# A change to a kernel

A Trainium2 kernel in raw Bass. Each change is traced through the code before it is run; then its result is given, and at the end why.

## The reference

~~~python
import numpy as np
import jax
import jax.numpy as jnp
def _softmax(x, axis=-1):
    return jax.nn.softmax(x, axis=axis)
def _gelu(x):
    return jax.nn.gelu(x, approximate=True)
def _silu(x):
    return jax.nn.silu(x)
def _sigmoid(x):
    return jax.nn.sigmoid(x)
def _layernorm(x, axis=-1, eps=1e-05):
    m = jnp.mean(x, axis=axis, keepdims=True)
    v = jnp.var(x, axis=axis, keepdims=True)
    return (x - m) / jnp.sqrt(v + eps)
def _scatter_add(tgt, idx, src, axis=0):
    return tgt.at[idx].add(src)
def _segment_sum(src, seg, n):
    return jax.ops.segment_sum(src, seg, n)
kernel_name = 'mk_cond_resid_d1_seqx_r2_f87d8e'
def setup_inputs(seed: int=0):
    np.random.seed(seed)
    _w = jnp.asarray
    def _rec_inputs():
        import jax
        import jax.numpy as jnp
        _rk = jax.random.key(seed)
        x = -7.109e-05 + 0.9999 * jax.random.normal(jax.random.fold_in(_rk, 1), (128, 128, 1024), jnp.float32)
        _lenS = 128 - jax.random.randint(jax.random.fold_in(_rk, 7), (128,), 0, max(1, 128 // 4) + 1, jnp.int32)
        _lenS2 = 128 - jax.random.randint(jax.random.fold_in(_rk, 8), (128,), 0, max(1, 128 // 4) + 1, jnp.int32)
        itok_B_0_7 = jax.random.randint(jax.random.fold_in(_rk, 11), (128,), 0, 8, jnp.int32)
        return (x, itok_B_0_7)
    x, itok_B_0_7 = _rec_inputs()
    def _L0_cond_setup():
        import jax, jax.numpy as jnp
        import numpy as np
        B, C, D, T, N_SUBJECTS = (128, 128, 128, 1024, 8)
        key = jax.random.key(seed)
        kx, ks, kw = jax.random.split(key, 3)
        x = jax.random.normal(kx, (B, C, T), dtype=jnp.float32)
        subjects = jax.random.randint(ks, (B,), 0, N_SUBJECTS, dtype=jnp.int64)
        weights = jax.random.normal(kw, (N_SUBJECTS, C, D), dtype=jnp.float32) * (1.0 / C ** 0.5)
        return {'x': x, 'subjects': subjects, 'weights': weights}
    _L0_cond_all = _L0_cond_setup()
    _L0_cond_in = {k: v for k, v in _L0_cond_all.items() if k in ('weights',)}
    del _L0_cond_all
    return {'x': x, 'itok_B_0_7': itok_B_0_7, 'L0_cond_weights': _L0_cond_in['weights']}
def reference(x, itok_B_0_7, L0_cond_weights):
    import jax
    import jax.numpy as jnp
    def _L0_cond_ref(x, subjects, weights):
        import jax, jax.numpy as jnp
        import numpy as np
        B, C, D, T, N_SUBJECTS = (128, 128, 128, 1024, 8)
        w = weights[subjects]
        out = jnp.einsum('bct,bcd->bdt', x, w)
        return out
    x = x + _L0_cond_ref(x, itok_B_0_7, L0_cond_weights)
    return x
_drawn_inputs = setup_inputs
def setup_inputs(seed=0):
    import zlib
    import numpy as np
    out = dict(_drawn_inputs(seed))
    spreads = {}
    factors = {}
    for name, (base, spread) in spreads.items():
        noise = np.random.default_rng([zlib.crc32(name.encode()), seed]).standard_normal(out[name].shape)
        drawn = base * np.exp(spread * noise) if base else spread * noise
        out[name] = jnp.asarray(drawn.astype(out[name].dtype))
    for name, factor in factors.items():
        out[name] = (out[name] * factor).astype(out[name].dtype)
    return out
~~~

## The kernel

This version passes the check below.

~~~python
import numpy as np
import concourse.bass as bass
from concourse import mybir
from contextlib import ExitStack
PSUM_BANK_COLS = 512
DMA_INC = 16
SLOTS = 8
PAIR = 2
PICK_AHEAD = 4
PRODUCTS = 2
LAST = 4
def subject_residual_kernel(nc, x, subjects, weights, out):
    f32, i32 = mybir.dt.float32, mybir.dt.int32
    B, C, T = x.shape
    S, _, D = weights.shape
    assert C == D == nc.NUM_PARTITIONS
    H, R = C // 2, 2
    TILES = B // 2
    LAPS, REST = divmod(TILES, SLOTS)
    assert REST == 0 and SLOTS % PRODUCTS == 0 and SLOTS >= 2 * PICK_AHEAD and PICK_AHEAD > PRODUCTS
    PAIRS, PAIR_SLOTS = TILES // PAIR, SLOTS // PAIR
    assert SLOTS % PAIR == 0 and LAST % PAIR == 0
    BANKS = T // PSUM_BANK_COLS
    SINGLE = (*range(PAIR), *range(TILES - LAST, TILES))
    SUBJECT_ROWS = 16
    def stores(pairs, place):
        return sum(PAIR if (pair * PAIR_SLOTS + place) * PAIR in SINGLE else 1 for pair in range(pairs))
    LOW, HIGH = slice(0, H), slice(H, C)
    EVEN, ODD = slice(0, H), slice(H, D)
    EVENS, ODDS = slice(0, S, 2), slice(1, S, 2)
    add = mybir.AluOpType.add
    x_of_pair = x.rearrange("(n j a) (h r) t -> n (a h) j (r t)", j=PAIR, a=2, r=R)
    out_of_pair = out.rearrange("(n j a) (h r) t -> n (a h) j (r t)", j=PAIR, a=2, r=R)
    with ExitStack() as ctx:
        x_ring = ctx.enter_context(nc.sbuf_tensor("x_ring", [C, SLOTS, R, T], f32))
        weight_halves = ctx.enter_context(nc.sbuf_tensor("weight_halves", [C, S // 2, R, D], f32))
        weight_bank = ctx.enter_context(nc.sbuf_tensor("weight_bank", [C, S, R, D], f32))
        weight_ring = ctx.enter_context(nc.sbuf_tensor("weight_ring", [C, SLOTS, R, D], f32))
        eye = ctx.enter_context(nc.sbuf_tensor("eye", [C, H], f32))
        subject_row = ctx.enter_context(nc.sbuf_tensor("subject_row", [SUBJECT_ROWS, B], i32))
        product = [[ctx.enter_context(nc.psum_tensor(f"product{i}_{a}", [D, T], f32)) for a in range(2)]
                   for i in range(PRODUCTS)]
        subjects_in = ctx.enter_context(nc.semaphore("subjects_in"))
        clamped = ctx.enter_context(nc.semaphore("clamped"))
        weights_in = ctx.enter_context(nc.semaphore("weights_in"))
        eye_zero = ctx.enter_context(nc.semaphore("eye_zero"))
        eye_low = ctx.enter_context(nc.semaphore("eye_low"))
        eye_high = ctx.enter_context(nc.semaphore("eye_high"))
        bank_low = ctx.enter_context(nc.semaphore("bank_low"))
        eyes_added = ctx.enter_context(nc.semaphore("eyes_added"))
        bank_high = ctx.enter_context(nc.semaphore("bank_high"))
        x_in = [ctx.enter_context(nc.semaphore(f"x_in{s}")) for s in range(PAIR_SLOTS)]
        x_out = [ctx.enter_context(nc.semaphore(f"x_out{s}")) for s in range(PAIR_SLOTS)]
        picked = ctx.enter_context(nc.semaphore("picked"))
        multiplied = ctx.enter_context(nc.semaphore("multiplied"))
        summed = ctx.enter_context(nc.semaphore("summed"))
        copied = ctx.enter_context(nc.semaphore("copied"))
        block = ctx.enter_context(nc.Block())
        @block.sync
        def _(sp):
            sp.dma_start(weight_halves[:, :, :, :],
                         weights.rearrange("(i a) (h r) d -> (a h) i (r d)", a=2, r=R)).then_inc(weights_in, DMA_INC)
            for pair in range(PAIRS):
                lap, place = divmod(pair, PAIR_SLOTS)
                if lap:
                    sp.wait_ge(x_out[place], stores(lap, place) * DMA_INC)
                sp.dma_start(x_ring[:, place * PAIR:(place + 1) * PAIR, :, :], x_of_pair[pair]).then_inc(x_in[place], DMA_INC)
        @block.gpsimd
        def _(pool):
            pool.memset(eye[:, :], 0.0).then_inc(eye_zero, 1)
            pool.wait_ge(eye_zero, 1)
            for begin, made in ((0, eye_low), (H, eye_high)):
                half = slice(begin, begin + H)
                pool.affine_select(eye[half, :], eye[half, :], pattern=[[-1, H]], base=0, channel_multiplier=1,
                                   compare_op=mybir.AluOpType.not_equal, fill=1.0).then_inc(made, 1)
        @block.vector
        def _(dve):
            def bank(half, source, subjects_of):
                return dve.tensor_copy(
                    weight_bank[half, subjects_of, :, :].rearrange("h i r (q k) -> h i r q k", q=2),
                    weight_halves[source, :, :, :].rearrange("h i r (k q) -> h i r q k", q=2))
            def add_eye(half, row, columns):
                cells = weight_bank[half, :, row, columns]
                return dve.tensor_tensor(cells, cells, eye[half, :].rearrange("h (s k) -> h s k", s=1).broadcast_to(
                    (H, S, H)), add)
            def subjects_of(tile):
                _, numbers = nc.values_load_multi_w_load_instructions(
                    subject_row[0:1, tile * 2:(tile + PICK_AHEAD) * 2], engines=(mybir.EngineType.DVE,), min_val=0,
                    max_val=S - 1, skip_runtime_bounds_check_because="DVE has clamped subject_row to 0 .. S - 1")
                return numbers
            def pick(slot, numbers):
                for subject, half in zip(numbers, (LOW, HIGH)):
                    done = dve.tensor_copy(weight_ring[half, slot, :, :], weight_bank[half, bass.ds(subject, 1), :, :])
                return done
            def sums(tile, slot):
                low, high = product[slot % PRODUCTS]
                dve.wait_ge(multiplied, tile + 1)
                dve.tensor_tensor(x_ring[LOW, slot, 0, :], low[LOW, :], x_ring[LOW, slot, 0, :], add)
                dve.tensor_tensor(x_ring[HIGH, slot, 1, :], high[HIGH, :], x_ring[HIGH, slot, 1, :], add).then_inc(summed, 1)
            dve.sem_inc(summed, PRODUCTS)
            dve.wait_ge(subjects_in, DMA_INC)
            dve.tensor_scalar(subject_row[0:1, :], subject_row[0:1, :], 0, S - 1, mybir.AluOpType.max,
                              mybir.AluOpType.min).then_inc(clamped, 1)
            dve.wait_ge(weights_in, DMA_INC)
            bank(LOW, LOW, EVENS)
            bank(LOW, HIGH, ODDS).then_inc(bank_low, 1)
            dve.wait_ge(eye_low, 1)
            dve.wait_ge(bank_low, 1)
            add_eye(LOW, 1, ODD)
            dve.wait_ge(eye_high, 1)
            dve.wait_ge(bank_high, 1)
            add_eye(HIGH, 0, EVEN).then_inc(eyes_added, 1)
            dve.wait_ge(eyes_added, 1)
            dve.wait_ge(clamped, 1)
            numbers = subjects_of(0)
            for tile in range(PICK_AHEAD):
                pick(tile, numbers[tile * 2:tile * 2 + 2]).then_inc(picked, 1)
            for tile in range(TILES):
                sums(tile, tile % SLOTS)
                ahead = tile + PICK_AHEAD
                if ahead < TILES:
                    if ahead % PICK_AHEAD == 0:
                        numbers = subjects_of(ahead)
                    own = ahead % PICK_AHEAD * 2
                    pick(ahead % SLOTS, numbers[own:own + 2])
        @block.scalar
        def _(act):
            def bank(half, source, subjects_of):
                return act.copy(
                    weight_bank[half, subjects_of, :, :].rearrange("h i r (q k) -> h i r q k", q=2),
                    weight_halves[source, :, :, :].rearrange("h i r (k q) -> h i r q k", q=2))
            def cross(tile, slot):
                low, high = product[slot % PRODUCTS]
                act.wait_ge(multiplied, tile + 1)
                act.copy(x_ring[LOW, slot, 1, :], low[HIGH, :])
                act.copy(x_ring[HIGH, slot, 0, :], high[LOW, :]).then_inc(copied, 1)
            def whole(tile):
                act.wait_ge(copied, tile + (PRODUCTS + 1))
                act.wait_ge(summed, tile + (PRODUCTS + 1))
            act.dma_start(subject_row[:, :], subjects.rearrange("(one b) -> one b", one=1).broadcast_to(
                (SUBJECT_ROWS, B))).then_inc(subjects_in, DMA_INC)
            act.sem_inc(copied, PRODUCTS)
            act.wait_ge(weights_in, DMA_INC)
            bank(HIGH, LOW, EVENS)
            bank(HIGH, HIGH, ODDS).then_inc(bank_high, 1)
            for tile in range(TILES):
                slot = tile % SLOTS
                place, j = divmod(slot, PAIR)
                cross(tile, slot)
                if tile in SINGLE:
                    whole(tile)
                    act.dma_start(out_of_pair[tile // PAIR, :, j, :], x_ring[:, slot, :, :]).then_inc(x_out[place], DMA_INC)
                elif j == PAIR - 1:
                    whole(tile)
                    act.dma_start(out_of_pair[tile // PAIR], x_ring[:, place * PAIR:(place + 1) * PAIR, :, :]).then_inc(
                        x_out[place], DMA_INC)
            for place in reversed(range(PAIR_SLOTS)):
                act.wait_ge(x_out[place], DMA_INC * stores(LAPS, place))
        @block.tensor
        def _(pe):
            def multiply(tile, slot, landed):
                pe.wait_ge(summed, tile + 1)
                pe.wait_ge(copied, tile + 1)
                if slot % PAIR == 0:
                    pe.wait_ge(x_in[slot // PAIR], landed)
                for n in range(BANKS):
                    cols = slice(n * PSUM_BANK_COLS, (n + 1) * PSUM_BANK_COLS)
                    for r in range(R):
                        for a, half in enumerate((LOW, HIGH)):
                            last = pe.matmul(product[slot % PRODUCTS][a][:, cols], weight_ring[half, slot, r, :],
                                             x_ring[half, slot, r, cols], start=r == 0, stop=r == R - 1,
                                             tile_position=(a * H, 0))
                last.then_inc(multiplied, 1)
            pe.wait_ge(picked, PRODUCTS)
            with pe.Fori(0, LAPS) as lap:
                for slot in range(SLOTS):
                    multiply(lap * SLOTS + slot, slot, lap * DMA_INC + DMA_INC)
def kernel(x, itok_B_0_7, L0_cond_weights):
    import concourse.bacc as bacc
    from concourse.bass_utils import run_bass_kernel_spmd
    nc = bacc.Bacc("TRN2", target_bir_lowering=False, num_devices=1)
    arrays = {"x": np.ascontiguousarray(x), "subjects": np.ascontiguousarray(itok_B_0_7),
              "weights": np.ascontiguousarray(L0_cond_weights)}
    given = [nc.dram_tensor(name, a.shape, mybir.dt.from_np(a.dtype), kind="ExternalInput").ap()
             for name, a in arrays.items()]
    out = nc.dram_tensor("out", arrays["x"].shape, mybir.dt.float32, kind="ExternalOutput").ap()
    subject_residual_kernel(nc, *given, out)
    return run_bass_kernel_spmd(nc, [arrays], core_ids=[0]).results[0]["out"]
~~~

## The check

Each version is built for the chip and then run in the instruction-level simulator with its race detector on. The run must end, and the outputs must be finite and agree with the reference within bounds. A version can fail by a data race, a semaphore race, a deadlock, NaN or inf, wrong values, a read of memory that it has not written, or a refusal by the build. The simulator fills memory that was never written with NaN and refuses most reads of bytes that still belong to an earlier tile. The race detector takes semaphore waits and drains, with what follows from them, as order. Queue order serves between TensorE's matmuls and transposes, except in the row-tile case below; on another engine it does not order a compute instruction's write after an earlier compute instruction's read, whatever the distance. It also counts as data races, when nothing orders them, two engines on one PSUM bank and 32-partition quadrant, reads included; two matmuls from different row tiles of one tiling mode into one bank and quadrant; and two Pool instructions in which different Q7 cores both read or both write the same 16 partitions, the cores being counted from each operand's start partition. A wait on an engine's compute instruction covers its earlier compute instructions. Most reads of SBUF or PSUM bytes last written under another tensor's name are refused, padding included.

## Change 1, to the kernel above

~~~diff
--- before.py
+++ after.py
@@ -4,11 +4,11 @@
 from contextlib import ExitStack
 PSUM_BANK_COLS = 512
 DMA_INC = 16
-SLOTS = 8
-PAIR = 2
+SLOTS = 16
+PLACE = 4
+LOADS_AHEAD = 3
 PICK_AHEAD = 4
 PRODUCTS = 2
-LAST = 4
 def subject_residual_kernel(nc, x, subjects, weights, out):
     f32, i32 = mybir.dt.float32, mybir.dt.int32
     B, C, T = x.shape
@@ -16,21 +16,22 @@
     assert C == D == nc.NUM_PARTITIONS
     H, R = C // 2, 2
     TILES = B // 2
-    LAPS, REST = divmod(TILES, SLOTS)
-    assert REST == 0 and SLOTS % PRODUCTS == 0 and SLOTS >= 2 * PICK_AHEAD and PICK_AHEAD > PRODUCTS
-    PAIRS, PAIR_SLOTS = TILES // PAIR, SLOTS // PAIR
-    assert SLOTS % PAIR == 0 and LAST % PAIR == 0
+    LAPS = TILES // SLOTS
+    assert TILES % SLOTS == 0 and SLOTS % PLACE == 0 and SLOTS % PRODUCTS == 0 and PICK_AHEAD > PRODUCTS
+    PLACES = SLOTS // PLACE
+    LOADS = ((0, 2), (2, 2), *((tile, PLACE) for tile in range(PLACE, TILES - PLACE, PLACE)), (TILES - 4, 2), (TILES - 2, 2))
+    STORES = ((0, 1), (1, 1), (2, 2), (4, 2), (6, 2), *((tile, PLACE) for tile in range(2 * PLACE, TILES - PLACE, PLACE)),
+              *((tile, 1) for tile in range(TILES - PLACE, TILES)))
     BANKS = T // PSUM_BANK_COLS
-    SINGLE = (*range(PAIR), *range(TILES - LAST, TILES))
     SUBJECT_ROWS = 16
-    def stores(pairs, place):
-        return sum(PAIR if (pair * PAIR_SLOTS + place) * PAIR in SINGLE else 1 for pair in range(pairs))
+    def stores_before(tile, place):
+        return sum(first < tile and first // PLACE % PLACES == place for first, _ in STORES)
     LOW, HIGH = slice(0, H), slice(H, C)
     EVEN, ODD = slice(0, H), slice(H, D)
     EVENS, ODDS = slice(0, S, 2), slice(1, S, 2)
     add = mybir.AluOpType.add
-    x_of_pair = x.rearrange("(n j a) (h r) t -> n (a h) j (r t)", j=PAIR, a=2, r=R)
-    out_of_pair = out.rearrange("(n j a) (h r) t -> n (a h) j (r t)", j=PAIR, a=2, r=R)
+    x_of_tile = x.rearrange("(n a) (h r) t -> (a h) n (r t)", a=2, r=R)
+    out_of_tile = out.rearrange("(n a) (h r) t -> (a h) n (r t)", a=2, r=R)
     with ExitStack() as ctx:
         x_ring = ctx.enter_context(nc.sbuf_tensor("x_ring", [C, SLOTS, R, T], f32))
         weight_halves = ctx.enter_context(nc.sbuf_tensor("weight_halves", [C, S // 2, R, D], f32))
@@ -49,8 +50,10 @@
         bank_low = ctx.enter_context(nc.semaphore("bank_low"))
         eyes_added = ctx.enter_context(nc.semaphore("eyes_added"))
         bank_high = ctx.enter_context(nc.semaphore("bank_high"))
-        x_in = [ctx.enter_context(nc.semaphore(f"x_in{s}")) for s in range(PAIR_SLOTS)]
-        x_out = [ctx.enter_context(nc.semaphore(f"x_out{s}")) for s in range(PAIR_SLOTS)]
+        x_in = [ctx.enter_context(nc.semaphore(f"x_in{s}")) for s in range(PLACES)]
+        x_out = [ctx.enter_context(nc.semaphore(f"x_out{s}")) for s in range(PLACES)]
+        x_second = ctx.enter_context(nc.semaphore("x_second"))
+        x_last = ctx.enter_context(nc.semaphore("x_last"))
         picked = ctx.enter_context(nc.semaphore("picked"))
         multiplied = ctx.enter_context(nc.semaphore("multiplied"))
         summed = ctx.enter_context(nc.semaphore("summed"))
@@ -60,11 +63,18 @@
         def _(sp):
             sp.dma_start(weight_halves[:, :, :, :],
                          weights.rearrange("(i a) (h r) d -> (a h) i (r d)", a=2, r=R)).then_inc(weights_in, DMA_INC)
-            for pair in range(PAIRS):
-                lap, place = divmod(pair, PAIR_SLOTS)
-                if lap:
-                    sp.wait_ge(x_out[place], stores(lap, place) * DMA_INC)
-                sp.dma_start(x_ring[:, place * PAIR:(place + 1) * PAIR, :, :], x_of_pair[pair]).then_inc(x_in[place], DMA_INC)
+            for i, (tile, count) in enumerate(LOADS):
+                slot = tile % SLOTS
+                place = slot // PLACE
+                if tile >= SLOTS:
+                    sp.wait_ge(x_out[place], stores_before(tile - tile % PLACE, place) * DMA_INC)
+                elif i == LOADS_AHEAD:
+                    sp.wait_ge(x_in[0], DMA_INC)
+                elif i > LOADS_AHEAD:
+                    sp.wait_ge(x_second, DMA_INC)
+                landed = x_second if tile == 2 else x_last if tile == TILES - 2 else x_in[place]
+                sp.dma_start(x_ring[:, slot:slot + count, :, :].rearrange("p s r t -> p s (r t)"),
+                             x_of_tile[:, tile:tile + count, :]).then_inc(landed, DMA_INC)
         @block.gpsimd
         def _(pool):
             pool.memset(eye[:, :], 0.0).then_inc(eye_zero, 1)
@@ -95,6 +105,10 @@
             def sums(tile, slot):
                 low, high = product[slot % PRODUCTS]
                 dve.wait_ge(multiplied, tile + 1)
+                if tile + PRODUCTS == 2:
+                    dve.wait_ge(x_second, DMA_INC)
+                if tile + PRODUCTS == TILES - 2:
+                    dve.wait_ge(x_last, DMA_INC)
                 dve.tensor_tensor(x_ring[LOW, slot, 0, :], low[LOW, :], x_ring[LOW, slot, 0, :], add)
                 dve.tensor_tensor(x_ring[HIGH, slot, 1, :], high[HIGH, :], x_ring[HIGH, slot, 1, :], add).then_inc(summed, 1)
             dve.sem_inc(summed, PRODUCTS)
@@ -143,26 +157,23 @@
             act.wait_ge(weights_in, DMA_INC)
             bank(HIGH, LOW, EVENS)
             bank(HIGH, HIGH, ODDS).then_inc(bank_high, 1)
-            for tile in range(TILES):
-                slot = tile % SLOTS
-                place, j = divmod(slot, PAIR)
-                cross(tile, slot)
-                if tile in SINGLE:
-                    whole(tile)
-                    act.dma_start(out_of_pair[tile // PAIR, :, j, :], x_ring[:, slot, :, :]).then_inc(x_out[place], DMA_INC)
-                elif j == PAIR - 1:
-                    whole(tile)
-                    act.dma_start(out_of_pair[tile // PAIR], x_ring[:, place * PAIR:(place + 1) * PAIR, :, :]).then_inc(
-                        x_out[place], DMA_INC)
-            for place in reversed(range(PAIR_SLOTS)):
-                act.wait_ge(x_out[place], DMA_INC * stores(LAPS, place))
+            for first, count in STORES:
+                for tile in range(first, first + count):
+                    cross(tile, tile % SLOTS)
+                whole(first + count - 1)
+                slot = first % SLOTS
+                act.dma_start(out_of_tile[:, first:first + count, :],
+                              x_ring[:, slot:slot + count, :, :].rearrange("p s r t -> p s (r t)")).then_inc(
+                    x_out[slot // PLACE], DMA_INC)
+            for place in range(PLACES):
+                act.wait_ge(x_out[place], DMA_INC * stores_before(TILES, place))
         @block.tensor
         def _(pe):
             def multiply(tile, slot, landed):
                 pe.wait_ge(summed, tile + 1)
                 pe.wait_ge(copied, tile + 1)
-                if slot % PAIR == 0:
-                    pe.wait_ge(x_in[slot // PAIR], landed)
+                if slot % PLACE == 0:
+                    pe.wait_ge(x_in[slot // PLACE], landed)
                 for n in range(BANKS):
                     cols = slice(n * PSUM_BANK_COLS, (n + 1) * PSUM_BANK_COLS)
                     for r in range(R):
~~~

### Trace

1. Hunks in order.
 - Constants: SLOTS 8→16, PAIR→PLACE=4, new LOADS_AHEAD=3, LAST removed.
 - Shape block: LAPS=4, PLACES=4, tables LOADS and STORES, `stores_before`, and DRAM views `x_of_tile`/`out_of_tile` with the tile as the second axis.
 - Semaphores: x_in and x_out keep four members each; x_second and x_last are new.
 - SP: load loop over LOADS, with new waits on x_in[0] and x_second.
 - DVE: two waits inside `sums`.
 - ACT: store loop over STORES, final waits in forward order.
 - PE: x_in wait on every fourth slot; the body now has 16 slots.

2. Space and names. Per partition: x_ring 16·2·1024·4 = 131072 B, weight_ring 16384, weight_bank 8192, weight_halves 4096, eye 256, subject_row 512. The total is 160512 B, far below the roughly 208 KiB the Trainium skill gives as usable on its SBUF page. PSUM is unchanged: four [128,1024] fp32 tensors at two banks each, eight banks in all. No use of PAIR, PAIR_SLOTS, SINGLE or LAST remains in DVE, ACT or PE code. `TILES`, `PLACES` and `STORES` are defined before any call that needs them.

3. Views. In `x.rearrange("(n a) (h r) t -> (a h) n (r t)")` the stride of a is 128·1024 = 131072 elements and h has 64 steps of 2048, also 131072, so a and h merge. Tile n holds batches 2n and 2n+1, as the old `(n j a)` gave with n·2+j. A load has source [128,count,2048]; `x_ring[...].rearrange("p s r t -> p s (r t)")` gives the same shape, and r and t are adjacent in the ring. Count 1 gives [128,1,2048] on both sides. Every slot+count stays at or below 16. Shapes agree.

4. Coverage. LOADS is (0,2),(2,2),(4,4),(8,4),(12,4),(16,4)…(56,4),(60,2),(62,2): all 64 tiles once. STORES is (0,1),(1,1),(2,2),(4,2),(6,2),(8,4)…(56,4), then 60, 61, 62, 63 singly: all 64 once. No store crosses a place.

5. x_in counts against PE's `landed` = lap·16+16. x_in[0] gets one increment from each of tiles 0, 16, 32, 48; x_in[1] from 4, 20, 36, 52; x_in[2] from 8, 24, 40, 56; x_in[3] from 12, 28, 44, 60. Tiles 2 and 62 go to x_second and x_last instead. At lap 3, slot 12, PE wants 64 on x_in[3] and four loads give 64. The thresholds match.

6. Question: does PE read tile 2 before its load lands? PE has no wait on x_second. `multiply(2)` does `pe.wait_ge(summed, 3)`. Summed starts at PRODUCTS=2 and reaches 3 only by the increment at the end of `sums(0)`. There `tile + PRODUCTS == 2` holds, so `dve.wait_ge(x_second, DMA_INC)` comes before that increment. Tile 3 needs summed 4, after sums(1), later still. For tile 62, PE needs summed 63, the increment of sums(60), and 60+2 = 62 = TILES−2 triggers the x_last wait. Tile 63 follows sums(61). DVE and ACT touch tiles 2, 3, 62 and 63 only after `multiplied`, so the order carries on to them.

7. Question: does a load overwrite a slot still being stored? SP trips:
 - i=0,1,2 have no wait; i=3 (tile 8) waits x_in[0]≥16; i=4 (tile 12) waits x_second≥16.
 - tile 16 waits x_out[0]≥48: stores 0, 1 and 2 cover tiles 0–3.
 - tile 20 waits x_out[1]≥32 (stores 4, 6); tile 24 waits 16; tile 28 waits 16.
 - middle, tile 36: stores 4, 6, 20 give 48.
 - tiles 60 and 62 both use `tile - tile % PLACE` = 60, so x_out[3]≥48 from stores 12, 28, 44. Store 44 covers slots 12–15.
 Each threshold is the complete sum of earlier increments, so the warning on the Trainium skill's DMA page about two DMAs sharing one semaphore, where a partial count passes early, needs a later increment able to fill in. The next-lap store on that place depends on the load behind this wait, so none can.

8. The exception to examine is the second x_out[3]≥48 wait, for tile 62. Can store 60 increment x_out[3] beside it? Store 60 follows `whole(60)`, which needs summed≥63, hence sums(60), hence x_last, hence the load of tile 62 issued after that wait. Store 60 is therefore ordered after it, and no ambiguous increment exists. x_second and x_last each have one increment.

9. Store completeness. For (8,4), ACT runs cross(8..11), then `whole(11)` waits copied≥14 and summed≥14, where both start at 2 and reach 14 after tile 11. Since copied and summed are raised in order by one engine each, tiles 8–10 are covered. ACT's own writes are fenced by the copied wait before the DMA reads them.

10. Deadlock question. sums(0) waits on a load issued unconditionally. sums(60) waits on the load of 62, which needs only stores through tile 47. ACT in `whole(t)` waits on sums(t), which needs multiplied t+1; ACT has already passed that in cross(t). PE's multiply(t+2) needs copied t+3, raised before `whole(t)`. The x_in[0] wait on SP needs only its own first load. No cycle appears.

11. Weight ring with 16 slots. pick(16) writes slot 0 after sums(12), which waited multiplied≥13, past matmul 0. Visibility: pick(t) precedes sums(t−3), and PE waits sums(t−2). Tiles 0 and 1 use picked≥2, while 2 and 3 follow sums(0). `subjects_of` still ends at 64·2 = 128 columns. Product parity slot%2 still follows tile parity because SLOTS is even.

12. End. Final counts: x_out[0] has 0,1,2,16,32,48 = 6, x_out[1] 5, x_out[2] 4, x_out[3] 7; ACT waits for each in full, so no store is left open. Register use of the longer PE body rests on the builder and is not visible; its values stay at 64 or below.

13. Weighing: no fault was found. The riskiest new access is PE's read of tiles 2–3 and 62–63 without a wait of its own; it is closed by the x_second and x_last waits in `sums` ahead of `.then_inc(summed, 1)`. The forecast is that the version passes.

Verdict before the run: it passes the check (chance of passing: 89 in 100).

### Result

The version passed the check. It also gave the right result on a Trainium2 chip.

## Why change 1 passed

A near version deadlocked:

~~~text
DeadlockException: Deadlock detected!
simulate(): machine quiescent with 13 timeline(s) still parked — deadlock:
  Core 0: ACT waits for DVE, DVE waits for SP, SP waits for ACT.
  The program has branches, so an instruction said to be still to come may never run.
  Core 0: ACT is stuck at I-1848 (DMACopy, kernel.py:165): summed (Sem121) is 62 and must be >= 63. DVE I-1592 (TensorTensor, kernel.py:113) would add 1, but comes 1 instruction after I-1591, where DVE is stuck; 3 more instructions would add to it.
  Core 0: DVE is stuck at I-1591 (TensorTensor, kernel.py:112): x_last (Sem118) is 0 and must be >= 16. SP I-85 (DMACopy, kernel.py:76) would add 16, but SP is stuck at it.
[cut]
~~~

From that version to this one:

~~~diff
--- before.py
+++ after.py
@@ -68,5 +68,5 @@
                 place = slot // PLACE
                 if tile >= SLOTS:
-                    sp.wait_ge(x_out[place], stores_before(tile, place) * DMA_INC)
+                    sp.wait_ge(x_out[place], stores_before(tile - tile % PLACE, place) * DMA_INC)
                 elif i == LOADS_AHEAD:
                     sp.wait_ge(x_in[0], DMA_INC)
~~~

The weakest place is the last place of the ring, whose load is split into (60, 2) and (62, 2) while stores 60 to 63 are single. The load of tile 62 must wait for the previous lap's stores of place 3 and for nothing newer.

`stores_before(tile - tile % PLACE, place)` rounds 62 to 60 and counts stores 12, 28 and 44, so SP waits for 48.

In the near version `stores_before(tile, place)` with 62 also counts stores 60 and 61, so SP waits for 80. Store 60 needs `whole(60)`, that is `summed` at 63. That increment ends `sums(60)`, where DVE waits on `x_last`, which only the load of tile 62 raises.

The message names this circle: ACT holds with `summed` at 62 of 63, DVE with `x_last` at 0 of 16, and SP is stuck at the load that would raise it. The value SP waits for is not in the printed part; 80 is counted from the code. Every other load from tile 16 on starts at a multiple of four, so the rounding changes only this one.

The rule comes from the code, and the message confirms it: a wait may not count increments that depend on the instruction behind it. The passing version completes in the simulator and gave the right result on the chip.

The trace in hindsight. Steps 7, 8 and 10 decided it: tiles 60 and 62 both wait for 48 from stores 12, 28 and 44, store 60 comes after the load of 62 through `x_last`, and that load needs only stores through tile 47. Step 8 describes the very chain that the near version closes into a circle. The recounts of 160512 B, the load and store tables, the final counts 6, 5, 4 and 7, and the `summed` values hold. Step 12 left the registers of the longer PE body to the builder; the result settles that, since the version built and ran.

To carry over. When loads and stores of a ring place are split into different pieces, count each load's wait by hand for the split pieces: it must take in all of the previous lap's stores and none of the current lap's that depend on that load.
